# A change to a kernel

A Trainium2 kernel in raw Bass. Each change is traced through the code before it is run; then its result is given, and at the end why.

## The inputs

The reference program's inputs, by name, type and shape:

~~~text
x: float32 [12500, 128]
src: int32 [212500]
dst: int32 [212500]
edge_attr_50: float32 [212500, 50]
edge_weight: float32 [212500]
L0_gnn_mlp_w1: float32 [50, 128]
L0_gnn_mlp_b1: float32 [128]
L0_gnn_mlp_w2: float32 [128, 128]
L0_gnn_mlp_b2: float32 [128]
L0_gnn_lin1_w: float32 [128, 128]
L0_gnn_lin2_w: float32 [128, 128]
L0_gnn_lin2_b: float32 [128]
L0_gnn_lin_w: float32 [128, 128]
L0_gnn_lin_b: float32 [128]
~~~

## The kernel

This version passes the check below.

~~~python
import numpy as np
import concourse.bass as bass
from concourse import mybir
from contextlib import ExitStack
NODES = 12500
EDGES = 212500
D = 128
NG = 50
TILE = 128
NT = -(-EDGES // TILE)
QT = 4
QE = QT * TILE
NQ = -(-NT // QT)
WIN = 64
WIDE = 512
NWIDE = -(-NODES // WIDE)
CHQ = 4
NCH = -(-NQ // CHQ)
LN2 = float(np.log(2.0))
CLAMP = 40.0
EPS = 1e-5
MAGIC = 12582912.0
NNT = -(-NODES // TILE)
NNC = -(-NODES // 512)
def done_by(c):
    return NQ - 1 if c == NNC - 1 else min(NQ - 1, -(-(c + 1) * 512 * EDGES // (NODES * QE)) + (4 if c < NNC - 5 else 2 if c < NNC - 2 else 0))
def starts(c):
    return done_by(c) + 6
STEPS = NQ + 10
FLAG_STEP = 18
Y_POOL = 3
NFL = -(-NT // 512)
AT_STEP = {starts(c): c for c in range(NNC)}
def quad(q):
    t0 = q * QT
    n = min(QT, NT - t0)
    last = min(TILE, EDGES - (t0 + n - 1) * TILE)
    return t0, n, last
def gnn_kernel(nc, x, src_t, dst_t, dbase, ew_t, attr_t, w1, b1, w2, b2, lin1, lin2, lin2b, lin, linb, eye, win, due,
               one, out):
    f32, bf16, i32 = mybir.dt.float32, mybir.dt.bfloat16, mybir.dt.int32
    ALU = mybir.AluOpType
    ACT = mybir.ActivationFunctionType
    XG_N, TB_N, X1_N, OH_N = 6, 4, 3, 3
    AT_N = 3
    xp = nc.dram_tensor("xp_scratch", (NODES, D), f32, kind="Internal").ap()
    ctx = ExitStack()
    with ctx:
        def sb(name, shape, dt=f32):
            return ctx.enter_context(nc.sbuf_tensor(name, shape, dt))
        def ps(name):
            return ctx.enter_context(nc.psum_tensor(name, [128, 512], f32))
        def sem(name):
            return ctx.enter_context(nc.semaphore(name))
        AG0 = 13 * WIDE
        AG = sb("AG", [128, NWIDE * WIDE])
        X = sb("X", [128, NNT * D])
        IX = sb("IX", [128, NT], i32)
        DI = sb("DI", [128, NT], i32)
        REL = sb("REL", [128, NT])
        CC = sb("CC", [128, NT])
        CK = sb("CK", [128, NT])
        BI = sb("BI", [128, NQ], i32)
        BF = sb("BF", [128, NQ])
        FM = sb("FM", [1, 2])
        TF = sb("TF", [128, 512])
        DUE = TF[0:1, 0:NQ]
        W1 = sb("W1", [NG + 1, D])
        W2 = sb("W2", [D, D])
        L1 = sb("L1", [D, D])
        L2 = sb("L2", [D, D])
        L3 = sb("L3", [D, D])
        EYE = sb("EYE", [D, D])
        WI = sb("WI", [128, WIDE])
        BB = sb("BB", [128, QT, D])
        B3 = sb("B3", [128, 2])
        ones = sb("ones", [128, 128], bf16)
        SCR = sb("SCR", [128, -(-NT // 2)])
        ST = SCR[:, 0:NNT * 6].rearrange("p (t s) -> p t s", s=6)
        VB = SCR[:, :].bitcast(bf16)[:, 0:NT]
        FT = sb("FT", [1, NT], i32)
        FL = sb("FL", [1, 1], i32)
        IX1 = sb("IX1", [128, 1], i32)
        D1 = sb("D1", [128, 2])
        C1 = sb("C1", [128, 1])
        BPB = sb("BPB", [128, 2, 512], bf16)
        BP = [BPB[:, i, :] for i in range(2)]
        BR = sb("BR", [128, 2, 2, D])
        AT = [sb(f"AT{i}", [NG + 1, CHQ * QE]) for i in range(AT_N)]
        TB = [sb(f"TB{i}", [128, 512]) for i in range(TB_N)]
        XG = [sb(f"XG{i}", [128, 512]) for i in range(XG_N)]
        OH = [sb(f"OH{i}", [128, QT, WIN]) for i in range(OH_N)]
        HALF = sb("HALF", [128, 1])
        MV = sb("MV", [128, NNT, 2])
        RV = sb("RV", [128, NNT])
        RS = sb("RS", [128, NNT])
        RT = sb("RT", [128, NNT])
        PX = [ps(f"PX{i}") for i in range(X1_N)]
        PW = [ps(f"PW{i}") for i in range(2)]
        PA = [ps(f"PA{i}") for i in range(2)]
        PF = ps("PF")
        PN = PW + PA
        ZT = [REL[:, 512 * i:512 * (i + 1)] for i in range(3)]
        s_wt = sem("s_wt")
        s_tb = sem("s_tb")
        s_bs = sem("s_bs")
        s_b3 = sem("s_b3")
        s_ix = sem("s_ix")
        s_dx = sem("s_dx")
        s_xn = [sem(f"s_xn{i}") for i in range(13)]
        s_v = sem("s_v")
        s_bp = sem("s_bp")
        s_cw = sem("s_cw")
        s_cst = sem("s_cst")
        s_sin = sem("s_sin")
        s_mv = sem("s_mv")
        s_y = sem("s_y")
        s_yp = sem("s_yp")
        s_nw = sem("s_nw")
        s_st = sem("s_st")
        s_rl = sem("s_rl")
        s_rs = sem("s_rs")
        s_ce = sem("s_ce")
        s_re = sem("s_re")
        s_pp = sem("s_pp")
        s_xe = sem("s_xe")
        s_xs = [sem(f"s_xs{i}") for i in range(XG_N)]
        s_ag = sem("s_ag")
        s_at = [sem(f"s_at{i}") for i in range(AT_N)]
        s_x1 = sem("s_x1")
        s_ex = sem("s_ex")
        s_ln = sem("s_ln")
        s_h = sem("s_h")
        s_w = sem("s_w")
        s_oh = sem("s_oh")
        s_g = [[sem(f"s_g{i}_{k}") for k in range(QT)] for i in range(XG_N)]
        s_m = sem("s_m")
        s_ab = sem("s_ab")
        s_pb = sem("s_pb")
        s_bb = sem("s_bb")
        s_sc = sem("s_sc")
        s_ac = sem("s_ac")
        s_f1 = sem("s_f1")
        s_fc = sem("s_fc")
        s_fx = sem("s_fx")
        s_fl = sem("s_fl")
        s_fh = sem("s_fh")
        s_f2 = sem("s_f2")
        s_fo = sem("s_fo")
        s_vb = sem("s_vb")
        s_fp = sem("s_fp")
        s_ft = sem("s_ft")
        s_za = sem("s_za")
        s_zb = sem("s_zb")
        s_zg = sem("s_zg")
        s_out = [sem(f"s_out{i}") for i in range(4)]
        def nodes(c):
            n0 = c * 512
            w = min(512, NODES - n0)
            return n0, w, [(o, min(TILE, w - o)) for o in range(0, w, TILE)]
        XC = 2
        NXC = -(-NNC // XC)
        def xchunk(j):
            n0 = j * XC * 512
            return n0, min(XC * 512, NODES - n0)
        BATCHES = [0, 2, 6, 10, 14, 18, 22, NNC]
        def batch(b):
            c0, c1 = BATCHES[b], BATCHES[b + 1]
            return c0, c1, 4 * c0, min(NNT, 4 * c1)
        first = ExitStack()
        def norm(e, c, ks, done):
            tiles = nodes(c)[2]
            ks = [k for k in ks if k < len(tiles)]
            if ks and c >= 4:
                e.wait_ge(s_ce, c - 3)
            for k in ks:
                t, m = 4 * c + k, tiles[k][1]
                ins = e.tensor_scalar(TB[c % 4][0:m, k * D:(k + 1) * D], X[0:m, t * D:(t + 1) * D],
                                      RS[0:m, t:t + 1], RV[0:m, t:t + 1], ALU.mult, ALU.add)
                if k == ks[-1]:
                    ins.then_inc(done, 1)
        block = first.enter_context(nc.Block())
        @block.sync
        def _(e):
            for j in range(NXC):
                n0, w = xchunk(j)
                full = w // TILE
                e.dma_start(X[:, n0:n0 + full * TILE].rearrange("p (t d) -> p t d", d=D),
                            x[n0:n0 + full * TILE, :].rearrange("(t p) d -> p t d", p=TILE)).then_inc(s_xn[j], 16)
                if w % TILE:
                    m = w % TILE
                    n1 = n0 + full * TILE
                    e.dma_start(X[0:m, n1:n1 + D], x[n1:n1 + m, :]).then_inc(s_xn[j], 16)
                if j == 1:
                    e.dma_start(EYE[:, :], eye).then_inc(s_wt, 16)
                    e.dma_start(L1[:, :], lin1).then_inc(s_wt, 16)
            def keep(c):
                n0, w, tiles = nodes(c)
                e.wait_ge(s_xe, c + 1)
                full = w // TILE
                slot = XG[c % XG_N]
                e.dma_start(xp[n0:n0 + full * TILE, :].rearrange("(t p) d -> p t d", p=TILE),
                            slot[:, 0:full * D].rearrange("p (t d) -> p t d", d=D)).then_inc(s_xs[c % XG_N], 16)
                if w % TILE:
                    n1 = n0 + full * TILE
                    e.dma_start(xp[n1:n1 + w % TILE, :],
                                slot[0:w % TILE, full * D:full * D + D]).then_inc(s_xs[c % XG_N], 16)
            tables = [(IX[:, :], src_t, s_ix), (CC[:, :], ew_t, s_tb),
                      (B3[:, 0:1], lin2b.rearrange("(p a) -> p a", a=1), s_bs),
                      (BR[:, 0, 0, :], b2.partition_broadcast(128), s_bs),
                      (BR[:, 0, 1, :], linb.partition_broadcast(128), s_bs),
                      (DI[:, :], dst_t, s_dx), (BI[:, :], dbase.partition_broadcast(128), s_dx),
                      (W1[0:NG, :], w1, s_dx), (W1[NG:NG + 1, :], b1.rearrange("(a d) -> a d", a=1), s_dx), (W2[:, :], w2, s_dx), (WI[:, :], win, s_dx),
                      (DUE, due.rearrange("(a q) -> a q", a=1), s_dx), (L2[:, :], lin2, s_dx), (L3[:, :], lin, s_dx)]
            tables += [(AT[i][NG:NG + 1, :], one, s_dx) for i in range(AT_N)]
            for c in range(NNC):
                keep(c)
                if c >= 3 and c % 2 and tables:
                    for _ in range(3 if c > 9 else 2):
                        if tables:
                            to, frm, done = tables.pop(0)
                            e.dma_start(to, frm).then_inc(done, 16)
            assert not tables
            def load(k):
                e0 = k * CHQ * QE
                w = min(CHQ * QE, EDGES - e0)
                if k >= AT_N:
                    e.wait_ge(s_x1, min(NQ, (k - AT_N + 1) * CHQ))
                e.dma_start(AT[k % AT_N][0:NG, 0:w], attr_t[:, e0:e0 + w]).then_inc(s_at[k % AT_N], 16)
            load(0)
            e.wait_ge(s_x1, 1)
            for k in range(1, AT_N):
                load(k)
            def store(c):
                n0, w, tiles = nodes(c)
                e.wait_ge(s_fo, c + 1)
                full = w // TILE
                e.dma_start(out[n0:n0 + full * TILE, :].rearrange("(t p) d -> p t d", p=TILE),
                            X[:, n0:n0 + full * TILE].rearrange("p (t d) -> p t d", d=D)).then_inc(s_out[c % 4], 16)
                if w % TILE:
                    n1 = n0 + full * TILE
                    e.dma_start(out[n1:n1 + w % TILE, :], X[0:w % TILE, n1:n1 + D]).then_inc(s_out[c % 4], 16)
            c = 0
            for k in range(AT_N, NCH):
                load(k)
                while c < NNC and (k - AT_N) * CHQ >= starts(c) + 6:
                    store(c)
                    c += 1
            for c in range(c, NNC):
                store(c)
            for i in range(4):
                e.wait_ge(s_out[i], 16 * len(range(i, NNC, 4)) + (16 if (NNC - 1) % 4 == i and NODES % TILE else 0))
        @block.gpsimd
        def _(e):
            e.memset(AG[:, 0:AG0], 0.0).then_inc(s_ag, 1)
            for c in range(NNC):
                if c in BATCHES:
                    e.wait_ge(s_nw, BATCHES.index(c) + 1)
                norm(e, c, range(Y_POOL), s_yp)
            e.memset(AG[:, AG0:], 0.0).then_inc(s_ag, 1)
            e.wait_ge(s_ix, 16)
            for i in range(XG_N):
                n = len(range(i, NNC, XG_N))
                e.wait_ge(s_xs[i], 16 * n + (16 if (NNC - 1) % XG_N == i and NODES % TILE else 0))
            for q in range(NQ):
                t0, n, last = quad(q)
                if q >= XG_N:
                    e.wait_ge(s_sc, q - XG_N + 1)
                for k in range(n):
                    p = last if k == n - 1 else TILE
                    e.indirect_dma_start(XG[q % XG_N][0:p, k * D:(k + 1) * D], None, xp,
                                         bass.IndirectOffsetOnAxis(ap=IX[0:p, t0 + k:t0 + k + 1], axis=0)
                                         ).then_inc(s_g[q % XG_N][k], 16)
        @block.scalar
        def _(e):
            def rstd(b):
                _, _, t0, t1 = batch(b)
                e.wait_ge(s_mv, b + 1)
                e.activation(RV[:, t0:t1], RV[:, t0:t1], ACT.Ln).then_inc(s_rl, 1)
                e.wait_ge(s_rl, b + 1)
                e.activation(RS[:, t0:t1], RV[:, t0:t1], ACT.Exp, scale=-0.5).then_inc(s_rs, 1)
            e.preload_act_table_set("natural_log_exp_and_others")
            def carry(c):
                n0, w, tiles = nodes(c)
                e.wait_ge(s_pp, c + 1)
                if c >= XG_N:
                    e.wait_ge(s_xs[c % XG_N], 16 * (c // XG_N))
                full = w // TILE * D
                ins = e.activation(XG[c % XG_N][:, 0:full], PN[c % 4][:, 0:full], ACT.Copy)
                if w % TILE:
                    m = w % TILE
                    ins = e.activation(XG[c % XG_N][0:m, full:full + D], PN[c % 4][0:m, full:full + D], ACT.Copy)
                ins.then_inc(s_xe, 1)
            def y_act(c):
                if c < NODES // 512:
                    if c in BATCHES:
                        e.wait_ge(s_nw, BATCHES.index(c) + 1)
                    if c >= 4:
                        e.wait_ge(s_ce, c - 3)
                    t = 4 * c + 3
                    e.activation(TB[c % 4][:, 3 * D:4 * D], X[:, t * D:(t + 1) * D], ACT.Relu,
                                 scale=RS[:, t:t + 1], bias=RV[:, t:t + 1]).then_inc(s_y, 1)
            rstd(0)
            y_act(0)
            for c in range(NNC + 1):
                for b in range(1, len(BATCHES) - 1):
                    if c == max(BATCHES[b] - 3, 1):
                        rstd(b)
                y_act(c + 1)
                if c < NNC:
                    n0, w, _ = nodes(c)
                    e.wait_ge(s_ce, c + 1)
                    if c >= 3:
                        e.wait_ge(s_pp, c - 2)
                    e.activation(ZT[c % 3][:, 0:w], PX[c % 3][:, 0:w], ACT.Relu).then_inc(s_re, 1)
                if 0 <= c - 1 < NNC:
                    carry(c - 1)
            e.wait_ge(s_cst, 1)
            e.wait_ge(s_cw, 1)
            e.activation(CK[:, :], CK[:, :], ACT.Sin, scale=float(np.pi)).then_inc(s_sin, 1)
            e.preload_act_table_set("natural_log_exp_and_others")
            e.wait_ge(s_bb, 1)
            for i in range(STEPS):
                q = i
                if q < NQ:
                    t0, n, last = quad(q)
                    w = (n - 1) * TILE + last
                    T = TB[q % TB_N]
                    e.wait_ge(s_x1, q + 1)
                    if q >= TB_N:
                        e.wait_ge(s_w, q - TB_N + 1)
                    e.activation(T[:, 0:w], PX[q % X1_N][:, 0:w], ACT.Abs).then_inc(s_ab, 1)
                    e.wait_ge(s_ab, q + 1)
                    e.activation(T[:, 0:w], T[:, 0:w], ACT.Exp, scale=-1.0).then_inc(s_ex, 1)
                    e.wait_ge(s_ex, q + 1)
                    e.activation(T[:, 0:w], T[:, 0:w], ACT.Ln, scale=0.5, bias=HALF[:, :]).then_inc(s_ln, 1)
                q = i - 1
                if 2 <= q < NQ:
                    t0, n, last = quad(q)
                    p = last if n == 1 else TILE
                    e.wait_ge(s_m, q - 1)
                    e.activation(PW[q % 2][0:p, 0:n * D], BB[0:p, 0:n, :].rearrange("p k d -> p (k d)"),
                                 ACT.Copy).then_inc(s_pb, 1)
                if i - 1 in AT_STEP:
                    c = AT_STEP[i - 1]
                    n0, w, _ = nodes(c)
                    e.wait_ge(s_fc, c + 1)
                    e.activation(TF[:, 0:w], TF[:, 0:w], ACT.Exp).then_inc(s_fx, 1)
                    e.wait_ge(s_fx, c + 1)
                    e.activation(TF[:, 0:w], TF[:, 0:w], ACT.Ln, scale=0.5, bias=HALF[:, :]).then_inc(s_fl, 1)
        @block.vector
        def _(e):
            chain = [0]
            def link(ins):
                chain[0] += 1
                ins.then_inc(s_v, 1)
                e.wait_ge(s_v, chain[0])
            e.memset(HALF[:, :], 0.5).then_inc(s_cst, 1)
            e.memset(ones[:, :], 1.0).then_inc(s_cst, 1)
            link(e.memset(BPB[:, :, :], 0.0))
            def moments(c):
                if c % XC == 0:
                    n0, w = xchunk(c // XC)
                    e.wait_ge(s_xn[c // XC], 32 if w % TILE else 16)
                _, w, tiles = nodes(c)
                if w % TILE:
                    link(e.memset(ST[:, NNT - 1, :], 1.0))
                for k, (_, m) in enumerate(tiles):
                    t = 4 * c + k
                    ins = e.bn_stats(ST[0:m, t, :], X[0:m, t * D:(t + 1) * D])
                ins.then_inc(s_st, 1)
            def means(c):
                e.wait_ge(s_st, c + 1)
                for k in range(len(nodes(c)[2])):
                    ins = e.bn_aggr(MV[:, 4 * c + k, :], ST[:, 4 * c + k, :])
                if c + 1 in BATCHES:
                    _, _, t0, t1 = batch(BATCHES.index(c + 1) - 1)
                    link(ins)
                    link(e.tensor_scalar_add(RT[:, t0:t1], MV[:, t0:t1, 1], EPS))
                    e.tensor_copy(RV[:, t0:t1], RT[:, t0:t1]).then_inc(s_mv, 1)
            def newton(b):
                _, _, t0, t1 = batch(b)
                e.wait_ge(s_rs, b + 1)
                link(e.tensor_tensor(RV[:, t0:t1], RS[:, t0:t1], RS[:, t0:t1], ALU.mult))
                link(e.tensor_tensor(RV[:, t0:t1], RV[:, t0:t1], RT[:, t0:t1], ALU.mult))
                link(e.tensor_scalar(RV[:, t0:t1], RV[:, t0:t1], -0.5, 1.5, ALU.mult, ALU.add))
                link(e.tensor_tensor(RS[:, t0:t1], RS[:, t0:t1], RV[:, t0:t1], ALU.mult))
                link(e.scalar_tensor_tensor(out=RV[:, t0:t1], in0=MV[:, t0:t1, 0], scalar=-1.0,
                                            in1=RS[:, t0:t1], op0=ALU.mult, op1=ALU.mult))
                e.sem_inc(s_nw)
            for step in range(NNC + 2):
                if step < NNC:
                    moments(step)
                for b in range(len(BATCHES) - 1):
                    if step == batch(b)[1] + 1:
                        newton(b)
                if 0 <= step - 1 < NNC:
                    means(step - 1)
            e.wait_ge(s_tb, 16)
            link(e.tensor_scalar(CK[:, :], CC[:, :], 0.05, MAGIC, ALU.mult, ALU.add))
            link(e.tensor_scalar_add(CK[:, :], CK[:, :], -MAGIC))
            e.scalar_tensor_tensor(out=CK[:, :], in0=CC[:, :], scalar=0.05, in1=CK[:, :],
                                   op0=ALU.mult, op1=ALU.subtract).then_inc(s_cw, 1)
            e.wait_ge(s_bs, 48)
            e.tensor_copy(BB[:, :, :], BR[:, 0, 0:1, :].to_broadcast([128, QT, D])).then_inc(s_bb, 1)
            half = [OH[i][:, :, :].rearrange("p k w -> p (k w)").bitcast(bf16).rearrange("p (k i d) -> p k i d", k=2, i=2)
                    for i in range(2)]
            B16 = [half[0][:, 0], half[0][:, 1], half[1][:, 0]]
            for k in range(3):
                src, rest = BR[:, k % 2, :, :], BR[:, 1 - k % 2, :, :]
                link(e.tensor_copy(B16[k], src))
                if k < 2:
                    link(e.tensor_tensor(rest, src, B16[k], ALU.subtract))
            for k in range(3):
                row = slice(32 * k, 32 * k + 1)
                for i in range(2):
                    e.tensor_copy(BP[i][row, :].rearrange("p (n d) -> p n d", d=D),
                                  B16[k][row, i:i + 1, :].to_broadcast([1, QT, D])).then_inc(s_b3, 1)
            e.wait_ge(s_b3, 6)
            e.tensor_scalar_add(B3[:, 1:2], B3[:, 0:1], -LN2).then_inc(s_bp, 1)
            e.wait_ge(s_bp, 1)
            e.wait_ge(s_sin, 1)
            link(e.tensor_tensor(CK[:, :], CK[:, :], CK[:, :], ALU.mult))
            link(e.tensor_scalar(CC[:, :], CK[:, :], -1.0, 1.0, ALU.mult, ALU.add))
            e.wait_ge(s_dx, 16 * (9 + AT_N))
            e.tensor_copy(BF[:, :], BI[:, :])
            e.wait_ge(s_pp, NNC)
            link(e.tensor_copy(REL[:, :], DI[:, :]))
            nf = NT // QT
            rel = REL[:, 0:nf * QT].rearrange("p (q t) -> p q t", t=QT)
            link(e.tensor_tensor(rel, rel, BF[:, 0:nf].unsqueeze(2).to_broadcast([128, nf, QT]), ALU.subtract))
            if NT % QT:
                link(e.tensor_scalar(REL[:, nf * QT:NT], REL[:, nf * QT:NT], BF[:, nf:nf + 1], None, ALU.subtract))
            e.wait_ge(s_ag, 2)
            tail = EDGES - (NT - 1) * TILE
            for i in range(STEPS):
                q = i - 1
                if 0 <= q < NQ:
                    t0, n, last = quad(q)
                    w = (n - 1) * TILE + last
                    e.wait_ge(s_ln, q + 1)
                    T = TB[q % TB_N]
                    e.scalar_tensor_tensor(out=T[:, 0:w], in0=PX[q % X1_N][:, 0:w], scalar=0.0,
                                           in1=T[:, 0:w], op0=ALU.max, op1=ALU.add).then_inc(s_h, 1)
                q = i - 3
                if 0 <= q < NQ:
                    t0, n, last = quad(q)
                    if q >= OH_N:
                        e.wait_ge(s_sc, q - OH_N + 1)
                    p = last if n == 1 else TILE
                    assert n == 1 or last == TILE
                    e.tensor_tensor(OH[q % OH_N][0:p, 0:n, :], WI[0:p, 0:WIN].unsqueeze(1).to_broadcast([p, n, WIN]),
                                    REL[0:p, t0:t0 + n].unsqueeze(2).to_broadcast([p, n, WIN]),
                                    ALU.is_equal).then_inc(s_oh, 1)
                    e.wait_ge(s_w, q + 1)
                    for k in range(n):
                        e.wait_ge(s_g[q % XG_N][k], 16 * (q // XG_N + 1))
                        G = XG[q % XG_N][0:p, k * D:(k + 1) * D]
                        ins = e.scalar_tensor_tensor(out=G, in0=PW[q % 2][0:p, k * D:(k + 1) * D],
                                                     scalar=CC[0:p, t0 + k:t0 + k + 1], in1=G,
                                                     op0=ALU.mult, op1=ALU.mult)
                    ins.then_inc(s_m, 1)
                q = i - 5
                if 0 <= q < NQ:
                    e.wait_ge(s_sc, q + 1)
                    if q:
                        e.wait_ge(s_ac, q)
                    base = e.value_load(BI[0:1, q:q + 1], min_val=0, max_val=NODES - 1)
                    A = AG[:, bass.ds(base, WIN)]
                    e.tensor_tensor(A, A, PA[q % 2][:, 0:WIN], ALU.add).then_inc(s_ac, 1)
                if i == FLAG_STEP:
                    link(e.memset(CK[:, NT - 1:NT], 0.0))
                    for p, a, b in ((TILE, 0, NT - 1), (tail, NT - 1, NT)):
                        link(e.tensor_scalar(CK[0:p, a:b], REL[0:p, a:b], WIN - 0.5, None, ALU.is_gt))
                        link(e.scalar_tensor_tensor(out=CK[0:p, a:b], in0=REL[0:p, a:b], scalar=-0.5, in1=CK[0:p, a:b],
                                                    op0=ALU.is_lt, op1=ALU.add))
                    link(e.tensor_copy(VB[:, :], CK[:, :]))
                    e.tensor_tensor(CK[:, :], CK[:, :], CC[:, :], ALU.mult).then_inc(s_vb, 1)
                if 0 <= i - FLAG_STEP - 2 < NFL:
                    j = i - FLAG_STEP - 2
                    a, b = j * 512, min(NT, j * 512 + 512)
                    e.wait_ge(s_fp, j + 1)
                    link(e.tensor_copy(FT[:, a:b], PF[0:1, 0:b - a]))
                    e.sem_inc(s_ft)
                    if j == NFL - 1:
                        link(e.tensor_reduce(FM[:, 0:1], FT[:, :], mybir.AxisListType.X, ALU.max))
                        link(e.tensor_tensor(DUE, BF[0:1, :], DUE, ALU.is_lt))
                        link(e.tensor_reduce(FM[:, 1:2], DUE, mybir.AxisListType.X, ALU.max))
                        link(e.tensor_tensor(FL[:, :], FM[:, 0:1], FM[:, 1:2], ALU.max))
                if i - 4 in AT_STEP:
                    c = AT_STEP[i - 4]
                    n0, w, _ = nodes(c)
                    full = w // TILE
                    e.wait_ge(s_f2, c + 1)
                    V = X[:, n0:n0 + full * TILE]
                    ins = e.tensor_tensor(V, PF[:, 0:full * D], V, ALU.add)
                    if w % TILE:
                        m = w % TILE
                        V = X[0:m, n0 + full * TILE:n0 + full * TILE + D]
                        ins = e.tensor_tensor(V, PF[0:m, full * D:full * D + D], V, ALU.add)
                    ins.then_inc(s_fo, 1)
                if i - 2 in AT_STEP:
                    c = AT_STEP[i - 2]
                    n0, w, _ = nodes(c)
                    e.wait_ge(s_fl, c + 1)
                    e.scalar_tensor_tensor(out=TF[:, 0:w], in0=PF[:, 0:w], scalar=B3[:, 1:2], in1=TF[:, 0:w],
                                           op0=ALU.add, op1=ALU.max).then_inc(s_fh, 1)
                if i - 1 in AT_STEP:
                    c = AT_STEP[i - 1]
                    n0, w, _ = nodes(c)
                    e.wait_ge(s_f1, c + 1)
                    if c:
                        e.wait_ge(s_f2, c)
                    e.tensor_scalar(TF[:, 0:w], PF[:, 0:w], B3[:, 0:1], CLAMP, ALU.add, ALU.min).then_inc(s_fc, 1)
        @block.tensor
        def _(e):
            def turn(c):
                n0, w, tiles = nodes(c)
                e.wait_ge(s_yp, c + 1)
                e.wait_ge(s_y, min(c + 1, NODES // 512))
                if c >= 3:
                    e.wait_ge(s_re, c - 2)
                for k, (o, m) in enumerate(tiles):
                    ins = e.transpose(PX[c % 3][:, o:o + m], TB[c % 4][0:m, k * D:(k + 1) * D], EYE[0:m, 0:m])
                ins.then_inc(s_ce, 1)
            e.wait_ge(s_wt, 32)
            turn(0)
            for c in range(NNC):
                if c + 1 < NNC:
                    turn(c + 1)
                n0, w, tiles = nodes(c)
                e.wait_ge(s_re, c + 1)
                if c >= 4:
                    e.wait_ge(s_xe, c - 3)
                for k, (o, m) in enumerate(tiles):
                    ins = e.matmul(PN[c % 4][0:m, k * D:(k + 1) * D], ZT[c % 3][:, o:o + m], L1[:, :],
                                   start=True, stop=True)
                ins.then_inc(s_pp, 1)
            e.wait_ge(s_dx, 16 * (9 + AT_N))
            e.wait_ge(s_bp, 1)
            e.wait_ge(s_cst, 2)
            for i in range(STEPS):
                q = i
                if q < NQ:
                    t0, n, last = quad(q)
                    w = (n - 1) * TILE + last
                    k = q // CHQ
                    e.wait_ge(s_at[k % AT_N], 16 * (k // AT_N + 1))
                    if q < X1_N:
                        e.wait_ge(s_re, NNC)
                    else:
                        e.wait_ge(s_h, q - X1_N + 1)
                    o = (q % CHQ) * QE
                    e.matmul(PX[q % X1_N][:, 0:w], W1[:, :], AT[k % AT_N][:, o:o + w], start=True,
                             stop=True).then_inc(s_x1, 1)
                q = i - 2
                if 0 <= q < NQ:
                    t0, n, last = quad(q)
                    e.wait_ge(s_h, q + 1)
                    if q < 2:
                        e.wait_ge(s_xe, NNC)
                    p = last if n == 1 else TILE
                    P = PW[q % 2]
                    if q < 2:
                        e.matmul(P[0:p, 0:n * D], ones[:, 0:p], BP[0][:, 0:n * D], start=True, stop=False,
                                 skip_group_check=True)
                    else:
                        e.wait_ge(s_pb, q - 1)
                    for k in range(n):
                        ins = e.matmul(P[0:p, k * D:(k + 1) * D], TB[q % TB_N][:, k * TILE:k * TILE + p], W2[:, :],
                                       start=False, stop=(k == n - 1), skip_group_check=True)
                    ins.then_inc(s_w, 1)
                q = i - 4
                if 0 <= q < NQ:
                    t0, n, last = quad(q)
                    e.wait_ge(s_m, q + 1)
                    e.wait_ge(s_oh, q + 1)
                    if q >= 2:
                        e.wait_ge(s_ac, q - 1)
                    for k in range(n):
                        p = last if k == n - 1 else TILE
                        ins = e.matmul(PA[q % 2][:, 0:WIN], XG[q % XG_N][0:p, k * D:(k + 1) * D],
                                       OH[q % OH_N][0:p, k, :], start=(k == 0), stop=(k == n - 1))
                    ins.then_inc(s_sc, 1)
                if 0 <= i - FLAG_STEP - 1 < NFL:
                    j = i - FLAG_STEP - 1
                    a, b = j * 512, min(NT, j * 512 + 512)
                    if j == 0:
                        e.wait_ge(s_vb, 1)
                    else:
                        e.wait_ge(s_ft, j)
                    e.matmul(PF[0:1, 0:b - a], ones[:, 0:1], VB[:, a:b], start=True, stop=True).then_inc(s_fp, 1)
                if i - 3 in AT_STEP:
                    c = AT_STEP[i - 3]
                    n0, w, tiles = nodes(c)
                    e.wait_ge(s_fh, c + 1)
                    for j, (o, m) in enumerate(tiles):
                        e.matmul(PF[0:m, j * D:(j + 1) * D], ones[:, 0:m], BP[1][:, 0:D], start=True, stop=False)
                        ins = e.matmul(PF[0:m, j * D:(j + 1) * D], TF[:, o:o + m], L3[:, :],
                                       start=False, stop=True)
                    ins.then_inc(s_f2, 1)
                if i in AT_STEP:
                    c = AT_STEP[i]
                    n0, w, _ = nodes(c)
                    e.wait_ge(s_ac, done_by(c) + 1)
                    e.wait_ge(s_fo, c)
                    e.matmul(PF[:, 0:w], L2[:, :], AG[:, n0:n0 + w], start=True, stop=True).then_inc(s_f1, 1)
        first.close()
        tail = EDGES - (NT - 1) * TILE
        flagged = nc.values_load(FL[0:1, 0:1], min_val=0, max_val=TILE)
        with nc.If(flagged > 0):
            nc.vector.tensor_copy(REL[:, :], DI[:, :])
            nc.all_engine_barrier()
            def fix(t, p):
                i = nc.sync.dma_start(AT[0][0:NG, 0:p], attr_t[:, bass.ds(t * TILE, p)])
                i.then_inc(s_za, 16)
                nc.sync.wait_ge(s_za, 16)
                nc.sync.sem_clear(s_za)
                nc.vector.tensor_copy(IX1[:, :], IX[:, bass.ds(t, 1)])
                nc.vector.tensor_copy(D1[:, 0:1], REL[:, bass.ds(t, 1)])
                nc.vector.tensor_copy(C1[:, :], CK[:, bass.ds(t, 1)])
                nc.all_engine_barrier()
                g = nc.gpsimd.indirect_dma_start(XG[0][0:p, 0:D], None, xp,
                                                 bass.IndirectOffsetOnAxis(ap=IX1[0:p, 0:1], axis=0))
                g.then_inc(s_zg, 16)
                nc.gpsimd.wait_ge(s_zg, 16)
                nc.gpsimd.dma_reset(range(s_zg.num, s_zg.num + 1))
                nc.gpsimd.sem_clear(s_zg)
                nc.tensor.matmul(PX[0][:, 0:p], W1[:, :], AT[0][:, 0:p], start=True, stop=True)
                nc.all_engine_barrier()
                T = TB[0][:, 0:p]
                nc.scalar.activation(T, PX[0][:, 0:p], ACT.Abs)
                nc.all_engine_barrier()
                nc.scalar.activation(T, T, ACT.Exp, scale=-1.0)
                nc.all_engine_barrier()
                nc.scalar.activation(T, T, ACT.Ln, scale=0.5, bias=HALF[:, :])
                nc.all_engine_barrier()
                nc.vector.scalar_tensor_tensor(out=T, in0=PX[0][:, 0:p], scalar=0.0, in1=T,
                                               op0=ALU.max, op1=ALU.add)
                nc.all_engine_barrier()
                nc.tensor.matmul(PW[0][0:p, 0:D], ones[:, 0:p], BP[0][:, 0:D], start=True, stop=False)
                nc.tensor.matmul(PW[0][0:p, 0:D], T, W2[:, :], start=False, stop=True)
                nc.all_engine_barrier()
                nc.vector.tensor_tensor(XG[0][0:p, 0:D], PW[0][0:p, 0:D], XG[0][0:p, 0:D], ALU.mult)
                nc.all_engine_barrier()
                with nc.Fori(0, NWIDE) as j:
                    nc.vector.tensor_scalar(TB[1][0:p, :], WI[0:p, :], D1[0:p, 0:1], C1[0:p, 0:1],
                                            ALU.is_equal, ALU.mult)
                    nc.all_engine_barrier()
                    nc.tensor.matmul(PA[0][:, :], XG[0][0:p, 0:D], TB[1][0:p, :], start=True, stop=True)
                    nc.vector.tensor_scalar_add(D1[:, 1:2], D1[:, 0:1], -float(WIDE))
                    nc.all_engine_barrier()
                    A = AG[:, bass.ds(j * WIDE, WIDE)]
                    nc.vector.tensor_tensor(A, A, PA[0][:, :], ALU.add)
                    nc.vector.tensor_copy(D1[:, 0:1], D1[:, 1:2])
                    nc.all_engine_barrier()
            with nc.Fori(0, NT - 1) as t:
                found = nc.values_load(FT[0:1, bass.ds(t, 1)], min_val=0, max_val=TILE)
                with nc.If(found > 0):
                    fix(t, TILE)
            found = nc.values_load(FT[0:1, NT - 1:NT], min_val=0, max_val=TILE)
            with nc.If(found > 0):
                fix(NT - 1, tail)
            nc.all_engine_barrier()
            def close(n0, w):
                full = w // TILE
                m = w % TILE
                R = TB[1]
                nc.sync.dma_start(R[:, 0:full * D].rearrange("p (t d) -> p t d", d=D),
                                  x[bass.ds(n0, full * TILE), :].rearrange("(t p) d -> p t d", p=TILE)
                                  ).then_inc(s_za, 16)
                if m:
                    nc.sync.dma_start(R[0:m, full * D:full * D + D], x[bass.ds(n0 + full * TILE, m), :]
                                      ).then_inc(s_zb, 16)
                    nc.sync.wait_ge(s_zb, 16)
                nc.sync.wait_ge(s_za, 16)
                nc.sync.sem_clear(s_za)
                nc.tensor.matmul(PF[:, 0:w], L2[:, :], AG[:, bass.ds(n0, w)], start=True, stop=True)
                nc.all_engine_barrier()
                T = TF[:, 0:w]
                nc.vector.tensor_scalar(T, PF[:, 0:w], B3[:, 0:1], CLAMP, ALU.add, ALU.min)
                nc.all_engine_barrier()
                nc.scalar.activation(T, T, ACT.Exp)
                nc.all_engine_barrier()
                nc.scalar.activation(T, T, ACT.Ln, scale=0.5, bias=HALF[:, :])
                nc.all_engine_barrier()
                nc.vector.scalar_tensor_tensor(out=T, in0=PF[:, 0:w], scalar=B3[:, 1:2], in1=T,
                                               op0=ALU.add, op1=ALU.max)
                nc.all_engine_barrier()
                parts = [(k, TILE) for k in range(full)] + ([(full, m)] if m else [])
                for k, p in parts:
                    nc.tensor.matmul(PW[0][0:p, k * D:(k + 1) * D], ones[:, 0:p], BP[1][:, 0:D],
                                     start=True, stop=False)
                    nc.tensor.matmul(PW[0][0:p, k * D:(k + 1) * D], TF[:, k * TILE:k * TILE + p], L3[:, :],
                                     start=False, stop=True)
                nc.all_engine_barrier()
                for a, b, p in [(0, full * D, TILE)] + ([(full * D, full * D + D, m)] if m else []):
                    nc.vector.tensor_tensor(R[0:p, a:b], PW[0][0:p, a:b], R[0:p, a:b], ALU.add)
                nc.all_engine_barrier()
                nc.sync.dma_start(out[bass.ds(n0, full * TILE), :].rearrange("(t p) d -> p t d", p=TILE),
                                  R[:, 0:full * D].rearrange("p (t d) -> p t d", d=D)).then_inc(s_za, 16)
                if m:
                    nc.sync.dma_start(out[bass.ds(n0 + full * TILE, m), :], R[0:m, full * D:full * D + D]
                                      ).then_inc(s_zb, 16)
                    nc.sync.wait_ge(s_zb, 32)
                nc.sync.wait_ge(s_za, 16)
                nc.sync.sem_clear(s_za)
                nc.all_engine_barrier()
            with nc.Fori(0, NODES // 512) as c:
                close(c * 512, 512)
            close(NODES // 512 * 512, NODES % 512)
def kernel(**inputs):
    import numpy as _np
    import concourse.bacc as _bacc
    from concourse import mybir as _mybir
    from concourse.bass_utils import run_bass_kernel_spmd as _run
    def tiles(a):
        a = _np.asarray(a)
        a = _np.concatenate([a, _np.zeros(NT * TILE - EDGES, a.dtype)])
        return _np.ascontiguousarray(a.reshape(NT, TILE).T)
    g = {k: _np.asarray(v) for k, v in inputs.items()}
    arrays = {
        "x": g["x"],
        "src_t": tiles(g["src"]),
        "dst_t": tiles(g["dst"]),
        "dbase": _np.ascontiguousarray(g["dst"][::QE]),
        "ew_t": tiles(g["edge_weight"]),
        "attr_t": _np.ascontiguousarray(g["edge_attr_50"].T),
        "w1": g["L0_gnn_mlp_w1"],
        "b1": g["L0_gnn_mlp_b1"],
        "w2": g["L0_gnn_mlp_w2"],
        "b2": g["L0_gnn_mlp_b2"],
        "lin1": g["L0_gnn_lin1_w"],
        "lin2": g["L0_gnn_lin2_w"],
        "lin2b": g["L0_gnn_lin2_b"],
        "lin": g["L0_gnn_lin_w"],
        "linb": g["L0_gnn_lin_b"],
        "eye": _np.eye(D, dtype=_np.float32),
        "due": _np.array([512 * sum(done_by(c) < q for c in range(NNC - 1)) for q in range(NQ)], _np.float32),
        "one": _np.ones((1, CHQ * QE), _np.float32),
        "win": _np.tile(_np.arange(WIDE, dtype=_np.float32), (TILE, 1)),
    }
    nc = _bacc.Bacc("TRN2", target_bir_lowering=False, num_devices=1)
    args = {n: nc.dram_tensor(n, a.shape, _mybir.dt.from_np(a.dtype), kind="ExternalInput").ap()
            for n, a in arrays.items()}
    args["out"] = nc.dram_tensor("out", (NODES, D), _mybir.dt.float32, kind="ExternalOutput").ap()
    gnn_kernel(nc, **args)
    r = _run(nc, [arrays], core_ids=[0])
    return r.results[0]["out"]
~~~

## The check

Each version is built for the chip and then run in the instruction-level simulator with its race detector on. The run must end, and the outputs must be finite and agree with the reference within bounds. A version can fail by a data race, a semaphore race, a deadlock, NaN or inf, wrong values, a read of memory that it has not written, or a refusal by the build. The simulator fills memory that was never written with NaN and refuses most reads of bytes that still belong to an earlier tile.

## Change 1, to the kernel above

~~~diff
--- before.py
+++ after.py
@@ -15,6 +15,7 @@
 WIDE = 512
 NWIDE = -(-NODES // WIDE)
 CHQ = 4
+ODD = 64
 NCH = -(-NQ // CHQ)
 LN2 = float(np.log(2.0))
 CLAMP = 40.0
@@ -41,7 +42,7 @@
     f32, bf16, i32 = mybir.dt.float32, mybir.dt.bfloat16, mybir.dt.int32
     ALU = mybir.AluOpType
     ACT = mybir.ActivationFunctionType
-    XG_N, TB_N, X1_N, OH_N = 6, 4, 3, 3
+    XG_N, TB_N, X1_N, OH_N = 6, 4, 4, 3
     AT_N = 3
     xp = nc.dram_tensor("xp_scratch", (NODES, D), f32, kind="Internal").ap()
     ctx = ExitStack()
@@ -65,7 +66,7 @@
         FM = sb("FM", [1, 2])
         TF = sb("TF", [128, 512])
         DUE = TF[0:1, 0:NQ]
-        W1 = sb("W1", [NG + 1, D])
+        W1 = sb("W1", [ODD + NG + 1, D])
         W2 = sb("W2", [D, D])
         L1 = sb("L1", [D, D])
         L2 = sb("L2", [D, D])
@@ -86,7 +87,7 @@
         BPB = sb("BPB", [128, 2, 512], bf16)
         BP = [BPB[:, i, :] for i in range(2)]
         BR = sb("BR", [128, 2, 2, D])
-        AT = [sb(f"AT{i}", [NG + 1, CHQ * QE]) for i in range(AT_N)]
+        AT = [sb(f"AT{i}", [ODD + NG + 1, CHQ // 2 * QE]) for i in range(AT_N)]
         TB = [sb(f"TB{i}", [128, 512]) for i in range(TB_N)]
         XG = [sb(f"XG{i}", [128, 512]) for i in range(XG_N)]
         OH = [sb(f"OH{i}", [128, QT, WIN]) for i in range(OH_N)]
@@ -97,9 +98,9 @@
         RT = sb("RT", [128, NNT])
         PX = [ps(f"PX{i}") for i in range(X1_N)]
         PW = [ps(f"PW{i}") for i in range(2)]
-        PA = [ps(f"PA{i}") for i in range(2)]
+        PA = ps("PA")
         PF = ps("PF")
-        PN = PW + PA
+        PN = PW + [PA, PX[3]]
         ZT = [REL[:, 512 * i:512 * (i + 1)] for i in range(3)]
         s_wt = sem("s_wt")
         s_tb = sem("s_tb")
@@ -210,23 +211,33 @@
                       (BR[:, 0, 0, :], b2.partition_broadcast(128), s_bs),
                       (BR[:, 0, 1, :], linb.partition_broadcast(128), s_bs),
                       (DI[:, :], dst_t, s_dx), (BI[:, :], dbase.partition_broadcast(128), s_dx),
-                      (W1[0:NG, :], w1, s_dx), (W1[NG:NG + 1, :], b1.rearrange("(a d) -> a d", a=1), s_dx), (W2[:, :], w2, s_dx), (WI[:, :], win, s_dx),
+                      (W1[0:NG, :], w1, s_dx), (W1[NG:NG + 1, :], b1.rearrange("(a d) -> a d", a=1), s_dx),
+                      (W1[ODD:ODD + NG, :], w1, s_dx),
+                      (W1[ODD + NG:ODD + NG + 1, :], b1.rearrange("(a d) -> a d", a=1), s_dx), (W2[:, :], w2, s_dx), (WI[:, :], win, s_dx),
                       (DUE, due.rearrange("(a q) -> a q", a=1), s_dx), (L2[:, :], lin2, s_dx), (L3[:, :], lin, s_dx)]
-            tables += [(AT[i][NG:NG + 1, :], one, s_dx) for i in range(AT_N)]
+            tables += [(AT[i][r + NG:r + NG + 1, :], one, s_dx) for i in range(AT_N) for r in (0, ODD)]
             for c in range(NNC):
                 keep(c)
                 if c >= 3 and c % 2 and tables:
-                    for _ in range(3 if c > 9 else 2):
+                    for _ in range(3):
                         if tables:
                             to, frm, done = tables.pop(0)
                             e.dma_start(to, frm).then_inc(done, 16)
             assert not tables
             def load(k):
-                e0 = k * CHQ * QE
-                w = min(CHQ * QE, EDGES - e0)
                 if k >= AT_N:
                     e.wait_ge(s_x1, min(NQ, (k - AT_N + 1) * CHQ))
-                e.dma_start(AT[k % AT_N][0:NG, 0:w], attr_t[:, e0:e0 + w]).then_inc(s_at[k % AT_N], 16)
+                for r in range(2):
+                    A = AT[k % AT_N][ODD * r:ODD * r + NG, :]
+                    if k < NCH - 1:
+                        e.dma_start(A.rearrange("p (j e) -> p j e", e=QE),
+                                    attr_t[:, k * CHQ * QE:(k + 1) * CHQ * QE].rearrange(
+                                        "p (j r e) -> p r j e", r=2, e=QE)[:, r]).then_inc(s_at[k % AT_N], 16)
+                    else:
+                        for j in range(CHQ // 2):
+                            e0 = (k * CHQ + 2 * j + r) * QE
+                            w = min(QE, EDGES - e0)
+                            e.dma_start(A[:, j * QE:j * QE + w], attr_t[:, e0:e0 + w]).then_inc(s_at[k % AT_N], 16)
             load(0)
             e.wait_ge(s_x1, 1)
             for k in range(1, AT_N):
@@ -422,7 +433,7 @@
             e.wait_ge(s_sin, 1)
             link(e.tensor_tensor(CK[:, :], CK[:, :], CK[:, :], ALU.mult))
             link(e.tensor_scalar(CC[:, :], CK[:, :], -1.0, 1.0, ALU.mult, ALU.add))
-            e.wait_ge(s_dx, 16 * (9 + AT_N))
+            e.wait_ge(s_dx, 16 * (11 + 2 * AT_N))
             e.tensor_copy(BF[:, :], BI[:, :])
             e.wait_ge(s_pp, NNC)
             link(e.tensor_copy(REL[:, :], DI[:, :]))
@@ -452,6 +463,18 @@
                     e.tensor_tensor(OH[q % OH_N][0:p, 0:n, :], WI[0:p, 0:WIN].unsqueeze(1).to_broadcast([p, n, WIN]),
                                     REL[0:p, t0:t0 + n].unsqueeze(2).to_broadcast([p, n, WIN]),
                                     ALU.is_equal).then_inc(s_oh, 1)
+                q = i - 4
+                if 0 <= q < NQ:
+                    e.wait_ge(s_sc, q + 1)
+                    if q:
+                        e.wait_ge(s_ac, q)
+                    base = e.value_load(BI[0:1, q:q + 1], min_val=0, max_val=NODES - 1)
+                    A = AG[:, bass.ds(base, WIN)]
+                    e.tensor_tensor(A, A, PA[:, 0:WIN], ALU.add).then_inc(s_ac, 1)
+                q = i - 3
+                if 0 <= q < NQ:
+                    t0, n, last = quad(q)
+                    p = last if n == 1 else TILE
                     e.wait_ge(s_w, q + 1)
                     for k in range(n):
                         e.wait_ge(s_g[q % XG_N][k], 16 * (q // XG_N + 1))
@@ -460,14 +483,6 @@
                                                      scalar=CC[0:p, t0 + k:t0 + k + 1], in1=G,
                                                      op0=ALU.mult, op1=ALU.mult)
                     ins.then_inc(s_m, 1)
-                q = i - 5
-                if 0 <= q < NQ:
-                    e.wait_ge(s_sc, q + 1)
-                    if q:
-                        e.wait_ge(s_ac, q)
-                    base = e.value_load(BI[0:1, q:q + 1], min_val=0, max_val=NODES - 1)
-                    A = AG[:, bass.ds(base, WIN)]
-                    e.tensor_tensor(A, A, PA[q % 2][:, 0:WIN], ALU.add).then_inc(s_ac, 1)
                 if i == FLAG_STEP:
                     link(e.memset(CK[:, NT - 1:NT], 0.0))
                     for p, a, b in ((TILE, 0, NT - 1), (tail, NT - 1, NT)):
@@ -536,23 +551,31 @@
                     ins = e.matmul(PN[c % 4][0:m, k * D:(k + 1) * D], ZT[c % 3][:, o:o + m], L1[:, :],
                                    start=True, stop=True)
                 ins.then_inc(s_pp, 1)
-            e.wait_ge(s_dx, 16 * (9 + AT_N))
+            e.wait_ge(s_dx, 16 * (11 + 2 * AT_N))
             e.wait_ge(s_bp, 1)
             e.wait_ge(s_cst, 2)
             for i in range(STEPS):
                 q = i
-                if q < NQ:
-                    t0, n, last = quad(q)
-                    w = (n - 1) * TILE + last
+                if q < NQ and q % 2 == 0:
                     k = q // CHQ
-                    e.wait_ge(s_at[k % AT_N], 16 * (k // AT_N + 1))
+                    e.wait_ge(s_at[k % AT_N], 32 * (k // AT_N + 1) + (32 if k == NCH - 1 else 0))
                     if q < X1_N:
                         e.wait_ge(s_re, NNC)
+                        e.wait_ge(s_xe, NNC)
                     else:
-                        e.wait_ge(s_h, q - X1_N + 1)
-                    o = (q % CHQ) * QE
-                    e.matmul(PX[q % X1_N][:, 0:w], W1[:, :], AT[k % AT_N][:, o:o + w], start=True,
-                             stop=True).then_inc(s_x1, 1)
+                        e.wait_ge(s_h, q - X1_N + 2)
+                    o = (q % CHQ) // 2 * QE
+                    _, n, last = quad(q + 1)
+                    w = [QE, (n - 1) * TILE + last]
+                    for a in (0, QE // 2):
+                        for r in range(2):
+                            b = min(a + QE // 2, w[r])
+                            if a < b:
+                                K = slice(ODD * r, ODD * r + NG + 1)
+                                ins = e.matmul(PX[(q + r) % X1_N][:, a:b], W1[K, :], AT[k % AT_N][K, o + a:o + b],
+                                               start=(a == 0), stop=(b == w[r]))
+                                if b == w[r]:
+                                    ins.then_inc(s_x1, 1)
                 q = i - 2
                 if 0 <= q < NQ:
                     t0, n, last = quad(q)
@@ -575,11 +598,11 @@
                     t0, n, last = quad(q)
                     e.wait_ge(s_m, q + 1)
                     e.wait_ge(s_oh, q + 1)
-                    if q >= 2:
-                        e.wait_ge(s_ac, q - 1)
+                    if q >= 1:
+                        e.wait_ge(s_ac, q)
                     for k in range(n):
                         p = last if k == n - 1 else TILE
-                        ins = e.matmul(PA[q % 2][:, 0:WIN], XG[q % XG_N][0:p, k * D:(k + 1) * D],
+                        ins = e.matmul(PA[:, 0:WIN], XG[q % XG_N][0:p, k * D:(k + 1) * D],
                                        OH[q % OH_N][0:p, k, :], start=(k == 0), stop=(k == n - 1))
                     ins.then_inc(s_sc, 1)
                 if 0 <= i - FLAG_STEP - 1 < NFL:
@@ -626,7 +649,7 @@
                 nc.gpsimd.wait_ge(s_zg, 16)
                 nc.gpsimd.dma_reset(range(s_zg.num, s_zg.num + 1))
                 nc.gpsimd.sem_clear(s_zg)
-                nc.tensor.matmul(PX[0][:, 0:p], W1[:, :], AT[0][:, 0:p], start=True, stop=True)
+                nc.tensor.matmul(PX[0][:, 0:p], W1[0:NG + 1, :], AT[0][0:NG + 1, 0:p], start=True, stop=True)
                 nc.all_engine_barrier()
                 T = TB[0][:, 0:p]
                 nc.scalar.activation(T, PX[0][:, 0:p], ACT.Abs)
@@ -647,11 +670,11 @@
                     nc.vector.tensor_scalar(TB[1][0:p, :], WI[0:p, :], D1[0:p, 0:1], C1[0:p, 0:1],
                                             ALU.is_equal, ALU.mult)
                     nc.all_engine_barrier()
-                    nc.tensor.matmul(PA[0][:, :], XG[0][0:p, 0:D], TB[1][0:p, :], start=True, stop=True)
+                    nc.tensor.matmul(PA[:, :], XG[0][0:p, 0:D], TB[1][0:p, :], start=True, stop=True)
                     nc.vector.tensor_scalar_add(D1[:, 1:2], D1[:, 0:1], -float(WIDE))
                     nc.all_engine_barrier()
                     A = AG[:, bass.ds(j * WIDE, WIDE)]
-                    nc.vector.tensor_tensor(A, A, PA[0][:, :], ALU.add)
+                    nc.vector.tensor_tensor(A, A, PA[:, :], ALU.add)
                     nc.vector.tensor_copy(D1[:, 0:1], D1[:, 1:2])
                     nc.all_engine_barrier()
             with nc.Fori(0, NT - 1) as t:
@@ -737,7 +760,7 @@
         "linb": g["L0_gnn_lin_b"],
         "eye": _np.eye(D, dtype=_np.float32),
         "due": _np.array([512 * sum(done_by(c) < q for c in range(NNC - 1)) for q in range(NQ)], _np.float32),
-        "one": _np.ones((1, CHQ * QE), _np.float32),
+        "one": _np.ones((1, CHQ // 2 * QE), _np.float32),
         "win": _np.tile(_np.arange(WIDE, dtype=_np.float32), (TILE, 1)),
     }
     nc = _bacc.Bacc("TRN2", target_bir_lowering=False, num_devices=1)
~~~

### Trace

1. The hunks in diff order:
- `ODD = 64` is added, and `X1_N` goes from 3 to 4.
- `W1` becomes 115 rows. `AT` becomes 115 rows by 1024 columns.
- `PA` becomes one bank, and `PN = PW + [PA, PX[3]]`.
- The tables gain two `W1` copies and three more ones rows, popped three at a time.
- `load` writes two row halves, each with its own increment of `s_at`.
- The `s_dx` waits become `16 * (11 + 2 * AT_N)`.
- VectorE's aggregate add moves to `q = i - 4`, between the one-hot and the message product.
- TensorE's first layer runs in pairs of quads, each split at column 256, with new `s_at`, `s_h` and `s_xe` waits.
- The scatter matmul waits `s_ac >= q` and uses one bank.
- The tail code names `PA` and slices `W1` and `AT`; `one` is shorter.

2. Sizes. NT = 1661, with 20 edges in the last tile. NQ = 416, since 415 quads hold 1660 tiles, so quad(415) gives n = 1, last = 20. NCH = 104, NNC = 25. PSUM holds 4 PX + 2 PW + PA + PF = 8 banks, exactly the eight there are. Each AT falls from 8192 to 4096 bytes per partition, so SBUF shrinks.

3. Tables. On `s_dx`: DI, BI, four W1 pieces, W2, WI, DUE, L2 and L3 make 11, plus 6 ones rows makes 17, or 272, matching `16 * (11 + 2 * 3)`. The list has 5 + 17 = 22 entries. The odd c from 3 to 23 are 11 trips with up to three pops each, so the assert holds. `s_bs` still reaches 48. Rows 51 to 63 of W1 and AT are never written; are they read? The slices `K` are 0:51 and 64:115, and the tail slices 0:NG + 1, so they are not.

4. `load`. For k = 0 the source view is [50, 2, 512], holding quads 0 and 2 for r = 0 and quads 1 and 3 for r = 1; the destination view is [50, 2, 512]. The reader uses `o = (q % CHQ) // 2 * QE`: q = 0 gives 0 and q = 2 gives 512, which matches. Each ordinary load adds 32. The last, k = 103, issues four DMAs and adds 64 on slot 1. That slot sees 34 ordinary loads plus the last: 1088 + 64 = 1152. The wait is 32 * 35 + 32 = 1152. Piece 415 has e0 = 212480 and w = 20, in bounds. A reload of a slot waits for all four `s_x1` counts of the previous chunk, and those matmuls followed the full `s_at` count.

5. First phase. Chunk c writes PN[c % 4], now PW0, PW1, PA, PX[3]. Transposes use PX[0..2], so there is no overlap. Before the main loop writes PX[3], `e.wait_ge(s_xe, NNC)` makes sure every carry has been read out. PA's first scatter is later on the same queue. Closed.

6. Row tiles. Even quads use partitions 0:51 and odd quads 64:115. The Trainium skill's page on PSUM warns that two row tiles writing one bank at once collide. Within a pair, r = 0 writes PX[q % 4] and r = 1 writes the next bank. Across pairs parity keeps PX[0] and PX[2] to row tile 0. Closed. The halves use `start=(a == 0)`: the first clears the written bits of the bank, and columns 256:512 then find clear bits and overwrite. The values are right by that page; whether a group check objects is not shown.

7. Bank reuse. For q = 4 the wait is s_h >= 3?
The expression is `q - X1_N + 2` = 2, which covers h(0) and h(1), the previous users of PX[0] and PX[1]. For q = 414 it is 412, covering h(410) and h(411). Both are correct.

8. The moved add. At VectorE step i the add for q = i - 4 waits on the scatter issued at TensorE step i. That scatter needs m(i - 4) and ac(i - 5), both in VectorE step i - 1. Before it, TensorE needs h(i - 3) for an even i and h(i - 2), from VectorE steps i - 2 and i - 1, and pb(i - 2) from ScalarE step i - 1, which waits for m(i - 4). No cycle is formed. Scatter q overwrites PA only after `s_ac >= q`, meaning ac(q - 1). The last add, q = 415, falls at i = 419 < 426. AG readers still wait for `done_by(c) + 1`.

9. Does `s_x1` still count quads in order? In a middle pair, q = 200, the issue order is (200, 0:256), (201, 0:256), (200, 256:512) with an increment, (201, 256:512) with an increment. The count reaches 201 once quad 200 is complete, then 202. In order.

10. The last pair, q = 414. Here `w = [512, 20]`. At a = 0, r = 0: b = 256, no increment. At a = 0, r = 1: b = min(256, 20) = 20, equal to `w[1]`, so this matmul increments `s_x1` from 414 to 415. At a = 256, r = 0: b = 512, and this matmul increments to 416. At a = 256, r = 1: b = 20, skipped. Quad 415 therefore announces itself before quad 414 is complete.

11. The reader. ScalarE at step 414 executes `e.wait_ge(s_x1, q + 1)`, which is 415, then `e.activation(T[:, 0:w], PX[q % X1_N][:, 0:w], ACT.Abs)` with w = 512 on PX[2]. The count of 415 comes from the 20-column matmul on PX[3]. The matmul writing PX[2][:, 256:512] comes later and may be running. Does another wait order it? `s_w >= 411` concerns quad 410, done at TensorE step 412. The `s_ab`, `s_ex` and `s_ln` chains are ScalarE's own. Nothing else stands before the read. TensorE's write and ScalarE's read meet in the same bank and the same columns without order, and the PSUM page calls such a meeting a collision.

12. Weighing. The increments of `s_x1` all come from one queue, so the fault is unordered data access. It sits near the end of the main loop but on a path every run takes. Stale columns of quad 410 could also give wrong values if the read ran ahead, ranked after the race. The forecast is a data race on PX[2] between the second half of quad 414 and its Abs.

Verdict before the run: it fails with a data race (chance of passing: 8 in 100).

### Result

The version failed with a data race.

~~~text
PsumBankConflict: PSUM bank conflict (core 0): Activation READ(PX2) and the earlier PE WRITE(PX2) both use PSUM bank 2, partitions 0-31, and nothing orders them: the earlier instruction is PE instruction #4528 and engine Activation is only synchronized with PE instructions through #4527.
Prior Instruction I-29936 :  PE Matmult out=[dt.float32@PX2_set+256:[[512, 128], [1, 256]]] in=[dt.float32@AT1_set+768:[[1024, 51], [1, 256]], dt.float32@W1_set:[[128, 51], [1, 128]]] start_tensor_calc=False stop_tensor_calc=True tile_size=(64, 128) tile_position=(0, 0)  update:S[s_x1]++1
Current Instruction I-10053 : ACT Activation wait:S[s_w]>=411 out=[dt.float32@TB2_set:[[512, 128], [1, 512]]] in=[dt.float32@PX2_set:[[512, 128], [1, 512]], 0, 1, 0] func=ActivationFunctionType.Abs  update:S[s_ab]++1
~~~

## Trying a fix

Steps 10 and 11 found this. PE #4528 is quad 414's W1/AT1 matmul on PX2+256; Activation, synchronized through #4527, is its Abs, with TB2's `s_w` at 411. Quad 414 must finish before quad 415 increments `s_x1`; only the short pair needs another issue order.

~~~diff
--- before.py
+++ after.py
@@ -568,13 +568,14 @@
                     _, n, last = quad(q + 1)
                     w = [QE, (n - 1) * TILE + last]
-                    for a in (0, QE // 2):
-                        for r in range(2):
-                            b = min(a + QE // 2, w[r])
-                            if a < b:
-                                K = slice(ODD * r, ODD * r + NG + 1)
-                                ins = e.matmul(PX[(q + r) % X1_N][:, a:b], W1[K, :], AT[k % AT_N][K, o + a:o + b],
-                                               start=(a == 0), stop=(b == w[r]))
-                                if b == w[r]:
-                                    ins.then_inc(s_x1, 1)
+                    parts = [(0, 0), (0, 1), (QE // 2, 0), (QE // 2, 1)]
+                    if w[1] <= QE // 2:
+                        parts = [(0, 0), (QE // 2, 0), (0, 1)]
+                    for a, r in parts:
+                        b = min(a + QE // 2, w[r])
+                        K = slice(ODD * r, ODD * r + NG + 1)
+                        ins = e.matmul(PX[(q + r) % X1_N][:, a:b], W1[K, :], AT[k % AT_N][K, o + a:o + b],
+                                       start=(a == 0), stop=(b == w[r]))
+                        if b == w[r]:
+                            ins.then_inc(s_x1, 1)
                 q = i - 2
                 if 0 <= q < NQ:
~~~

For quad 414 both halves now precede the 20 columns of quad 415, so `s_x1` reaches 415 from the second half on PX[2] and 416 from PX[3]. The total stays 416, and full pairs keep their alternating row tiles. No wait is added and none stands between the reordered matmuls, so no cycle can arise. What remains is a fault behind the first one, in the last quads or the tail; the `s_at` total of 1152 and the `s_h` wait of 412 speak against it. Chance of passing: 90 in 100.

The patched version passed the check.

The pass confirms that the short pair's issue order was the only thing the check objected to; the patched version was not run on a chip. The patch cures the fault: the count again follows quad order. It adds no wait and gives up only the alternation of row tiles in the last pair. No other pair has a short quad, so no second place needs mending.

## Why change 1 failed

The rule comes from the code: a wait on a bare count such as `s_x1` names a quad only if the increments come in quad order. Before the change each quad had one matmul, so its queue order gave that; full pairs still do. A chip is exposed too: the Trainium skill's PSUM page makes simultaneous access to a bank and quadrant an error with wrong reads, and an early read could take quad 410's columns (not run).

The trace in hindsight. The forecast was right. Steps 10 and 11 decided it: the first by tracing the short pair's increments, the second by following the count to its reader and finding no other wait that orders it.

Step 6 left open whether a group check objects to the split `start=(a == 0)`. The patched version keeps that split and passed, which settles it for this kernel. The moved add, the single PA bank, the row tiles and the `s_at` totals also stand unchanged in the patched version. The stale columns named in step 12 belong to the same fault and can no longer be read there.

To carry over. When the work of several tiles is interleaved and each tile's last piece increments one shared counter, trace the ragged last group: a short tile can finish in an earlier round and its increment can pass for that of its unfinished neighbour.
